# Re-plan of how score masking is shared among PE, GpSimd and VectorE, with the neighbour masks, the V evacuation and the order of the attention tail rescheduled by hand

A Trainium2 kernel in raw Bass, reviewed for correctness before it was run.

## The reference

~~~python
import numpy as np
import jax
import jax.numpy as jnp
def _softmax(x, axis=-1):
    return jax.nn.softmax(x, axis=axis)
def _gelu(x):
    return jax.nn.gelu(x, approximate=True)
def _silu(x):
    return jax.nn.silu(x)
def _sigmoid(x):
    return jax.nn.sigmoid(x)
def _layernorm(x, axis=-1, eps=1e-05):
    m = jnp.mean(x, axis=axis, keepdims=True)
    v = jnp.var(x, axis=axis, keepdims=True)
    return (x - m) / jnp.sqrt(v + eps)
def _scatter_add(tgt, idx, src, axis=0):
    return tgt.at[idx].add(src)
def _segment_sum(src, seg, n):
    return jax.ops.segment_sum(src, seg, n)
kernel_name = 'mk_adj_preln_d1_adj_r2_3db841'
def setup_inputs(seed: int=0):
    np.random.seed(seed)
    _w = jnp.asarray
    def _rec_inputs():
        import jax
        import jax.numpy as jnp
        _gk = jax.random.key(seed)
        x = -0.001547 + 1.001 * jax.random.normal(jax.random.fold_in(_gk, 1), (512, 128), jnp.float32)
        _a = jax.random.bernoulli(jax.random.fold_in(_gk, 2), 0.00390625, (512, 512))
        _a = jnp.logical_or(_a, jnp.swapaxes(_a, -1, -2))
        _a = jnp.logical_or(_a, jnp.eye(512, dtype=bool))
        adj = _a.astype(jnp.int32)
        return (x, adj)
    x, adj = _rec_inputs()
    def _L0_gnn_setup():
        import jax, jax.numpy as jnp
        import numpy as np
        BT, BN, D, H = (512, 512, 128, 8)
        DH = D // H
        key = jax.random.key(seed)
        ks = jax.random.split(key, 16)
        s = 1.0 / np.sqrt(D)
        return {'h_target': jax.random.normal(ks[0], (BT, D), jnp.float32), 'h_neigh': jax.random.normal(ks[1], (BN, D), jnp.float32), 'adjacency': jax.random.randint(ks[2], (BT, BN), 0, 2, jnp.int32), 'edge_types': jax.random.randint(ks[3], (BT, BN), 0, 2, jnp.int32), 'Wq': jax.random.normal(ks[4], (D, D), jnp.float32) * s, 'bq': jnp.zeros((D,), jnp.float32), 'Wk': jax.random.normal(ks[5], (D, D), jnp.float32) * s, 'bk': jnp.zeros((D,), jnp.float32), 'Wv': jax.random.normal(ks[6], (D, D), jnp.float32) * s, 'bv': jnp.zeros((D,), jnp.float32), 'Wo': jax.random.normal(ks[7], (D, D), jnp.float32) * s, 'bo': jnp.zeros((D,), jnp.float32), 'E': jax.random.normal(ks[8], (2, D), jnp.float32)}
    _L0_gnn_all = _L0_gnn_setup()
    _L0_gnn_in = {k: v for k, v in _L0_gnn_all.items() if k in ('h_neigh', 'Wq', 'bq', 'Wk', 'bk', 'Wv', 'bv', 'Wo', 'bo', 'E')}
    del _L0_gnn_all
    return {'x': x, 'adj': adj, 'L0_gnn_h_neigh': _L0_gnn_in['h_neigh'], 'L0_gnn_Wq': _L0_gnn_in['Wq'], 'L0_gnn_bq': _L0_gnn_in['bq'], 'L0_gnn_Wk': _L0_gnn_in['Wk'], 'L0_gnn_bk': _L0_gnn_in['bk'], 'L0_gnn_Wv': _L0_gnn_in['Wv'], 'L0_gnn_bv': _L0_gnn_in['bv'], 'L0_gnn_Wo': _L0_gnn_in['Wo'], 'L0_gnn_bo': _L0_gnn_in['bo'], 'L0_gnn_E': _L0_gnn_in['E']}
def reference(x, adj, L0_gnn_h_neigh, L0_gnn_Wq, L0_gnn_bq, L0_gnn_Wk, L0_gnn_bk, L0_gnn_Wv, L0_gnn_bv, L0_gnn_Wo, L0_gnn_bo, L0_gnn_E):
    import jax
    import jax.numpy as jnp
    def _L0_gnn_ref(h_target, h_neigh, adjacency, edge_types, Wq, bq, Wk, bk, Wv, bv, Wo, bo, E):
        import jax, jax.numpy as jnp
        import numpy as np
        BT, BN, D, H = (512, 512, 128, 8)
        DH = D // H
        Bt, d = h_target.shape
        Bn = h_neigh.shape[0]
        msg = h_neigh[None, :, :] + E[edge_types]
        q = (h_target @ Wq.T + bq).reshape(Bt, H, DH)
        k = (msg @ Wk.T + bk).reshape(Bt, Bn, H, DH)
        v = (msg @ Wv.T + bv).reshape(Bt, Bn, H, DH)
        scores = jnp.einsum('bhd,bnhd->bhn', q, k) / np.sqrt(DH).astype(np.float32)
        mask = adjacency[:, None, :] == 0
        scores = jnp.where(mask, jnp.float32(-1000000000.0), scores)
        attn = jax.nn.softmax(scores, axis=-1)
        attn = jnp.where(mask, jnp.float32(0.0), attn)
        out = jnp.einsum('bhn,bnhd->bhd', attn, v).reshape(Bt, d)
        return out @ Wo.T + bo
    h = jnp.maximum(_layernorm(x, axis=-1), 0.0)
    x = x + _L0_gnn_ref(h, L0_gnn_h_neigh, adj, adj, L0_gnn_Wq, L0_gnn_bq, L0_gnn_Wk, L0_gnn_bk, L0_gnn_Wv, L0_gnn_bv, L0_gnn_Wo, L0_gnn_bo, L0_gnn_E)
    return x
_drawn_inputs = setup_inputs
def setup_inputs(seed=0):
    import zlib
    import numpy as np
    out = dict(_drawn_inputs(seed))
    spreads = {'L0_gnn_bq': (0.0, 0.368),
     'L0_gnn_bk': (0.0, 0.8),
     'L0_gnn_bv': (0.0, 0.1),
     'L0_gnn_bo': (0.0, 0.1)}
    factors = {}
    for name, (base, spread) in spreads.items():
        noise = np.random.default_rng([zlib.crc32(name.encode()), seed]).standard_normal(out[name].shape)
        drawn = base * np.exp(spread * noise) if base else spread * noise
        out[name] = jnp.asarray(drawn.astype(out[name].dtype))
    for name, factor in factors.items():
        out[name] = (out[name] * factor).astype(out[name].dtype)
    return out
~~~

## The kernel before

This version passed the check below.

~~~python
from contextlib import ExitStack
import concourse.bass as bass
from concourse import mybir
B, N, D, H = 512, 512, 128, 8
DH = D // H
P = 128
BT, NT = B // P, N // P
PARTS, SLOTS = 3, 6
SLOT_PARTS = {"q": (0, 0, 1, 1, 0, 2), "k": (0, 1, 0, 1, 2, 0)}
HOME = {"q": (0, 2, 5), "k": (0, 1, 4)}
SIDE = {"q": 0, "k": 1}
PAIR_ROWS = DH * SLOTS
MAX_ROWS = 2
STACK = PAIR_ROWS + MAX_ROWS
G = 2
HG = H // G
CT = P // HG
MASKED = -(2.0**30)
FLOOR = -(2.0**29)
TINY = 1e-30
EPS = 1e-5
A_BANKS = (0, 3, 4)
A_AHEAD = 8
B_BANKS = (1, 2, 6)
ACC_BANK, MAX_BANK, MISC_BANK = 5, 7, 4
K_BANK, Q_BANKS, HT_BANKS, V_BANK = 0, (1, 2), (3, 4), 5
PICK_BANK = {"k": 6, "q": 7}
WARM_BANK, FILL_BANK = 5, 2
POOL_TILE = 2
ORDER = [(h, t) for h in range(H - 2) for t in range(NT)] + [(h, t) for t in range(NT) for h in (H - 2, H - 1)]
AT = {tile: k for k, tile in enumerate(ORDER)}
ON_DVE = [(5, 0), (5, 2), (6, 0), (7, 0), (7, 1), (6, 2), (7, 2)]
LIVE_TILES = (1, 3)
ON_POOL = [(h, t) for h, t in ORDER if h < H - 2 and t in LIVE_TILES] + [(H - 2, 1)]
FIRST_PV_AT = (20, 21, 22, 23)
LAST_PV_AT = 29
def a_tiles_before(k):
    return min(H * BT, A_AHEAD + -(-(5 * (k + 1)) // 4))
def count_upto(tiles, tile):
    return tiles.index(tile) + 1
PIECES = ((0, 2), (2, BT - 2))
HALVES = 2
HB = B // HALVES
HT = BT // HALVES
TAIL_ACC, TAIL_SUMS, TAIL_SPREAD, TAIL_OUT = (0, 3), (4, 6), (1, 2), (5, 7)
WARM_UP = 10
KEEP_WARM = 1
def gnn_kernel(nc, x_in, adj_b, adj_n, pack_k, pack_w, bias_rows, out):
    f32, bf16, i32 = mybir.dt.float32, mybir.dt.bfloat16, mybir.dt.int32
    ACT = mybir.ActivationFunctionType
    ALU = mybir.AluOpType
    ctx = ExitStack()
    with ctx:
        def sb(name, shape, dt=f32):
            return ctx.enter_context(nc.sbuf_tensor(name, shape, dt))
        def sem(name):
            return ctx.enter_context(nc.semaphore(name))
        xt = sb("xt", [P, BT, D])
        xn = sb("xn", [P, BT, D])
        stats = sb("stats", [P, BT, 6])
        mean_var = sb("mean_var", [P, BT, 2])
        std = sb("std", [P, BT])
        rstd = sb("rstd", [P, BT])
        eps = sb("eps", [P, 1])
        warm = sb("warm", [P, 1])
        warm2 = sb("warm2", [P, 1])
        hT = sb("hT", [P, B])
        pk = sb("pk", [P, N + D + 4])
        hnT, wkT = pk[:, 0:N], pk[:, N:N + D]
        bq_col, bk_col, e1_col = (pk[:, N + D + i:N + D + i + 1] for i in range(3))
        pw = sb("pw", [P, 4 * D])
        wqT, wvT = pw[:, 0:D], pw[:, D:2 * D]
        brow = sb("brow", [P, 2 * D])
        bv_row, bo_row = brow[:, 0:D], brow[:, D:2 * D]
        msgT = sb("msgT", [P, N])
        split = sb("split", [P, SLOTS, 2, B], bf16)
        stack = sb("stack", [P, H, 2, B], bf16)
        adj_b_sb = sb("adj_b_sb", [P, BT * N], i32)
        adj_n_sb = sb("adj_n_sb", [P, NT * B], i32)
        mask_b = sb("mask_b", [P, BT, N], bf16)
        mask_n = sb("mask_n", [P, NT, B], bf16)
        V = sb("V", [P, NT, H, CT])
        masked_scores = sb("masked_scores", [P, len(A_BANKS), N], bf16)
        live = sb("live", [P, len(LIVE_TILES), B], i32)
        masked_n = sb("masked_n", [P, len(ON_DVE), B])
        row_max = sb("row_max", [P, H, BT])
        max_parts = sb("max_parts", [P, H, BT, MAX_ROWS], bf16)
        prob = sb("prob", [P, H, NT, B])
        ident = sb("ident", [P, P])
        ident16 = sb("ident16", [P, P], bf16)
        minus16 = sb("minus16", [P, P], bf16)
        ones = sb("ones", [P, 512], bf16)
        pick = {"q": sb("q_pick", [P, PARTS, PAIR_ROWS], bf16), "k": sb("k_pick", [P, PARTS, PAIR_ROWS], bf16)}
        pick_sum = sb("pick_sum", [P, HG])
        U = sb("U", [P, G, B])
        recip = sb("recip", [P, G, BT * HG])
        tiny = sb("tiny", [P, 1])
        ctxT = sb("ctxT", [P, G, B])
        resid = sb("resid", [P, BT, D])
        y = sb("y", [P, BT, D])
        ps = ctx.enter_context(nc.psum_tensor("ps", [P, 8, 512], f32))
        x_loaded, pk_loaded, pw_loaded, rows_loaded = (
            sem("x_loaded"), sem("pk_loaded"), sem("pw_loaded"), sem("rows_loaded"))
        adj_b_loaded, adj_n_loaded, ones_loaded = sem("adj_b_loaded"), sem("adj_n_loaded"), sem("ones_loaded")
        stacked = [sem(f"stacked{h}") for h in range(H)]
        stored = [sem(f"stored{i}") for i in range(HALVES)]
        eps_set, idents_zero, idents_ready, pick_ready, v_ones = (
            sem("eps_set"), sem("idents_zero"), sem("idents_ready"), sem("pick_ready"), sem("v_ones"))
        msg_ready, stats_ready, mean_ready, std_ready, rstd_ready, xn_ready = (
            sem("msg_ready"), sem("stats_ready"), sem("mean_ready"), sem("std_ready"), sem("rstd_ready"),
            sem("xn_ready"))
        xT_ready = [sem(f"xT_ready{i}") for i in range(HALVES)]
        hT_ready = [sem(f"hT_ready{i}") for i in range(HALVES)]
        k_projected, k_part_ready, k_part_taken, k_copied = (
            sem("k_projected"), sem("k_part_ready"), sem("k_part_taken"), sem("k_copied"))
        q_projected = [sem(f"q_projected{i}") for i in range(HALVES)]
        q_part_ready = [sem(f"q_part_ready{i}") for i in range(HALVES)]
        q_part_taken = [sem(f"q_part_taken{i}") for i in range(HALVES)]
        q_copied = sem("q_copied")
        picked = {"q": sem("q_picked"), "k": sem("k_picked")}
        pick_placed = {"q": sem("q_pick_placed"), "k": sem("k_pick_placed")}
        ones_set, picks_zero, picks_set = sem("ones_set"), sem("picks_zero"), sem("picks_set")
        v_projected, v_ready = sem("v_projected"), sem("v_ready")
        mask_b_ready, mask_n_ready, mask_b_pool_ready, last_mask_n_ready = (
            sem("mask_b_ready"), sem("mask_n_ready"), sem("mask_b_pool_ready"), sem("last_mask_n_ready"))
        live_ready, cut_done = sem("live_ready"), sem("cut_done")
        masked_ready = sem("masked_ready")
        scores_b, max_found, high_ready, max_split, max_turned, max_placed = (
            sem("scores_b"), sem("max_found"), sem("high_ready"), sem("max_split"), sem("max_turned"),
            sem("max_placed"))
        scores_n, exp_done, pv_done, u_ready = sem("scores_n"), sem("exp_done"), sem("pv_done"), sem("u_ready")
        sums_turned, tiny_ready, recip_ready, recip_spread, ctx_ready = (
            sem("sums_turned"), sem("tiny_ready"), sem("recip_ready"), sem("recip_spread"), sem("ctx_ready"))
        out_projected, resid_ready, y_ready = sem("out_projected"), sem("resid_ready"), sem("y_ready")
        block = ctx.enter_context(nc.Block())
        @block.sync
        def _(sp):
            sp.dma_start(xt[:, :, :], x_in).then_inc(x_loaded, 16)
            sp.dma_start(pw[:, :], pack_w).then_inc(pw_loaded, 16)
            sp.dma_start(brow[:, :], bias_rows.to_broadcast([P, 2 * D])).then_inc(rows_loaded, 16)
            sp.wait_ge(ones_set, 1)
            sp.dma_start(stack[PAIR_ROWS:STACK, :, SIDE["k"], :],
                         ones[0:MAX_ROWS, :].rearrange("p (h n) -> p h n", h=1).to_broadcast([MAX_ROWS, H, N])
                         ).then_inc(ones_loaded, 16)
            sp.wait_ge(k_part_ready, PARTS)
            sp.wait_ge(k_copied, 2)
            for i in range(HALVES):
                sp.wait_ge(q_part_ready[i], PARTS)
            sp.wait_ge(q_copied, 2)
            for h in range(1, H):
                sp.dma_start(stack[0:PAIR_ROWS, h, :, :], split[h:P:H, :, :, :]).then_inc(stacked[h], 16)
            sp.wait_ge(y_ready, 1)
            sp.dma_start(out[:, 0:PIECES[0][1] * D], y[:, 0:PIECES[0][1], :]).then_inc(stored[0], 16)
            sp.wait_ge(stored[0], 16)
        @block.gpsimd
        def _(pool):
            nc.gpsimd.memset(eps[:, :], EPS).then_inc(eps_set, 1)
            nc.gpsimd.memset(ident16[:, :], 0.0)
            nc.gpsimd.memset(ident[:, :], 0.0)
            nc.gpsimd.memset(minus16[:, :], 0.0)
            nc.gpsimd.memset(pick_sum[:, :], 0.0).then_inc(idents_zero, 1)
            pool.wait_ge(idents_zero, 1)
            for m, value in ((ident16, 1.0), (ident, 1.0), (minus16, -1.0)):
                nc.gpsimd.affine_select(out=m[:, :], in_=m[:, :], compare_op=ALU.not_equal, fill=value, base=0,
                                        pattern=[[-1, P]], channel_multiplier=1).then_inc(idents_ready, 1)
            nc.gpsimd.affine_select(out=pick_sum[:, :], in_=pick_sum[:, :], compare_op=ALU.not_equal, fill=1.0,
                                    base=-DH, pattern=[[-CT, HG]], channel_multiplier=1).then_inc(pick_ready, 1)
            nc.gpsimd.memset(V[:, :, :, :], 1.0).then_inc(v_ones, 1)
            nc.gpsimd.memset(tiny[:, :], TINY).then_inc(tiny_ready, 1)
            pool.wait_ge(tiny_ready, 1)
            for j in range(HG):
                nc.gpsimd.memset(tiny[j * CT:j * CT + DH, :], 0.0).then_inc(tiny_ready, 1)
            pool.wait_ge(tiny_ready, 1 + HG)
            pool.wait_ge(adj_b_loaded, 16)
            for t in range(POOL_TILE, BT):
                nc.gpsimd.tensor_scalar(mask_b[:, t, :], adj_b_sb[:, t * N:(t + 1) * N], 0.0, MASKED,
                                        ALU.is_equal, ALU.mult).then_inc(mask_b_pool_ready, 1)
            def split_max(h):
                pool.wait_ge(max_found, (h + 1) * BT)
                nc.gpsimd.tensor_copy(max_parts[:, h, :, 0], row_max[:, h, :]).then_inc(high_ready, 1)
                pool.wait_ge(high_ready, h + 1)
                nc.gpsimd.tensor_tensor(max_parts[:, h, :, 1], row_max[:, h, :], max_parts[:, h, :, 0],
                                        ALU.subtract).then_inc(max_split, 1)
            def cut(h, t):
                pool.wait_ge(exp_done, AT[h, t] + 1)
                bits = prob[:, h, t, :].bitcast(i32)
                nc.gpsimd.tensor_tensor(bits, bits, live[:, LIVE_TILES.index(t), :], ALU.mult).then_inc(cut_done, 1)
            pool.wait_ge(x_loaded, 16)
            pool.wait_ge(rows_loaded, 16)
            nc.gpsimd.tensor_tensor(resid[:, :, :], xt[:, :, :],
                                    bo_row.rearrange("p (t c) -> p t c", t=1).to_broadcast([P, BT, D]),
                                    ALU.add).then_inc(resid_ready, 1)
            split_max(0)
            split_max(1)
            pool.wait_ge(live_ready, 1)
            for h in range(H - 2):
                cut(h, 1)
                split_max(h + 2)
                cut(h, 3)
            cut(H - 2, 1)
        @block.scalar
        def _(act):
            act.dma_start(pk[:, :], pack_k).then_inc(pk_loaded, 16)
            act.dma_start(adj_b_sb[:, :], adj_b).then_inc(adj_b_loaded, 16)
            act.dma_start(adj_n_sb[:, :], adj_n).then_inc(adj_n_loaded, 16)
            act.wait_ge(eps_set, 1)
            nc.scalar.activation(warm[:, :], eps[:, :], ACT.Sqrt)
            act.wait_ge(pk_loaded, 16)
            nc.scalar.activation(msgT[:, :], hnT, ACT.Identity, bias=e1_col).then_inc(msg_ready, 1)
            act.wait_ge(mean_ready, 1)
            nc.scalar.activation(std[:, :], mean_var[:, :, 1], ACT.Sqrt, bias=eps[:, :]).then_inc(std_ready, 1)
            def take_k_part(n):
                if n == 0:
                    act.wait_ge(k_projected, 1)
                else:
                    act.wait_ge(k_part_taken, n)
                nc.scalar.activation(split[:, HOME["k"][n], SIDE["k"], :], ps[:, K_BANK, :], ACT.Identity,
                                     bias=bk_col).then_inc(k_part_ready, 1)
            def take_q_part(n):
                if n == 0:
                    act.wait_ge(q_projected[0], 1)
                else:
                    act.wait_ge(q_part_taken[0], n)
                nc.scalar.activation(split[:, HOME["q"][n], SIDE["q"], 0:HB], ps[:, Q_BANKS[0], 0:HB], ACT.Identity,
                                     bias=bq_col).then_inc(q_part_ready[0], 1)
            take_k_part(0)
            act.wait_ge(xT_ready[1], 1)
            nc.scalar.activation(hT[:, HB:B], ps[:, HT_BANKS[1], 0:HB], ACT.Relu).then_inc(hT_ready[1], 1)
            take_k_part(1)
            take_q_part(0)
            take_k_part(2)
            take_q_part(1)
            take_q_part(2)
            act.wait_ge(picked["k"], 1)
            nc.scalar.activation(stack[0:PAIR_ROWS, 0, SIDE["k"], :], ps[0:PAIR_ROWS, PICK_BANK["k"], :],
                                 ACT.Copy).then_inc(pick_placed["k"], 1)
            nc.scalar.activation(warm2[:, :], eps[:, :], ACT.Exp)
            def place_max(h):
                act.wait_ge(max_turned, h + 1)
                nc.scalar.activation(stack[PAIR_ROWS:STACK, h, SIDE["q"], :], ps[PAIR_ROWS:STACK, MAX_BANK, :],
                                     ACT.Copy).then_inc(max_placed, 1)
            place_max(0)
            for k, (h, t) in enumerate(ORDER):
                if k == FIRST_PV_AT[-1] + 4:
                    act.wait_ge(pv_done, 1)
                    act.wait_ge(tiny_ready, 1 + HG)
                    nc.scalar.activation(U[:, 0, :], ps[:, ACC_BANK, :], ACT.Identity,
                                         bias=tiny[:, :]).then_inc(u_ready, 1)
                if (h, t) in ON_DVE:
                    act.wait_ge(masked_ready, count_upto(ON_DVE, (h, t)))
                    scores = masked_n[:, ON_DVE.index((h, t)), :]
                else:
                    act.wait_ge(scores_n, k + 1)
                    scores = ps[:, B_BANKS[k % len(B_BANKS)], :]
                nc.scalar.activation(prob[:, h, t, :], scores, ACT.Exp, scale=DH ** -0.5).then_inc(exp_done, 1)
                if t == 1 and h < H - 2:
                    place_max(h + 1)
                if (h, t) == (H - 3, NT - 1):
                    place_max(H - 1)
            for i, (first, tiles) in enumerate(PIECES):
                act.wait_ge(pv_done, 2 + i)
                nc.scalar.activation(U[:, 1, first * P:(first + tiles) * P], ps[:, TAIL_ACC[i], 0:tiles * P],
                                     ACT.Identity, bias=tiny[:, :]).then_inc(u_ready, 1)
            act.wait_ge(y_ready, 2)
            act.dma_start(out[:, PIECES[1][0] * D:BT * D], y[:, PIECES[1][0]:BT, :]).then_inc(stored[1], 16)
            act.wait_ge(stored[1], 16)
        @block.vector
        def _(dve):
            nc.vector.memset(ones[:, :], 1.0).then_inc(ones_set, 1)
            nc.vector.memset(pick["q"][:, :, :], 0.0).then_inc(picks_zero, 1)
            nc.vector.memset(pick["k"][:, :, :], 0.0).then_inc(picks_zero, 1)
            dve.wait_ge(picks_zero, 2)
            dve.wait_ge(idents_ready, 1)
            head_0 = ident16[:, 0:D:H]
            for name in ("q", "k"):
                for slot in range(SLOTS):
                    last = nc.vector.tensor_copy(
                        pick[name][:, SLOT_PARTS[name][slot], slot:PAIR_ROWS:SLOTS], head_0)
            last.then_inc(picks_set, 1)
            dve.wait_ge(x_loaded, 16)
            for t in range(BT):
                last = nc.vector.bn_stats(stats[:, t, :], xt[:, t, :])
            last.then_inc(stats_ready, 1)
            dve.wait_ge(stats_ready, 1)
            for t in range(BT):
                last = nc.vector.bn_aggr(mean_var[:, t, :], stats[:, t, :])
            last.then_inc(mean_ready, 1)
            dve.wait_ge(std_ready, 1)
            nc.vector.reciprocal(rstd[:, :], std[:, :]).then_inc(rstd_ready, 1)
            dve.wait_ge(mean_ready, 1)
            dve.wait_ge(rstd_ready, 1)
            for t in range(BT):
                nc.vector.tensor_scalar(xn[:, t, :], xt[:, t, :], mean_var[:, t, 0:1], rstd[:, t:t + 1],
                                        ALU.subtract, ALU.mult).then_inc(xn_ready, 1)
            def copy_slots(name, n, ready):
                home = HOME[name][n]
                others = [s for s in range(SLOTS) if SLOT_PARTS[name][s] == n and s != home]
                step = 3 if len(others) > 1 else 1
                nc.vector.tensor_copy(
                    split[:, others[0]:others[-1] + 1:step, SIDE[name], :],
                    split[:, home:home + 1, SIDE[name], :].to_broadcast([P, len(others), B])).then_inc(ready, 1)
            def take_q_part(n):
                if n == 0:
                    dve.wait_ge(q_projected[1], 1)
                else:
                    dve.wait_ge(q_part_taken[1], n)
                nc.vector.tensor_scalar(split[:, HOME["q"][n], SIDE["q"], HB:B], ps[:, Q_BANKS[1], 0:HB], bq_col, None,
                                        ALU.add).then_inc(q_part_ready[1], 1)
            def make_mask_b(t):
                dve.wait_ge(adj_b_loaded, 16)
                nc.vector.tensor_scalar(mask_b[:, t, :], adj_b_sb[:, t * N:(t + 1) * N], 0.0, MASKED,
                                        ALU.is_equal, ALU.mult).then_inc(mask_b_ready, 1)
            dve.wait_ge(xT_ready[0], 1)
            nc.vector.tensor_scalar(hT[:, 0:HB], ps[:, HT_BANKS[0], 0:HB], 0.0, None, ALU.max).then_inc(hT_ready[0], 1)
            dve.wait_ge(k_part_ready, 1)
            copy_slots("k", 0, k_copied)
            take_q_part(0)
            dve.wait_ge(k_part_ready, 2)
            copy_slots("k", 1, k_copied)
            make_mask_b(0)
            take_q_part(1)
            dve.wait_ge(q_part_ready[0], 1)
            dve.wait_ge(q_part_ready[1], 1)
            copy_slots("q", 0, q_copied)
            take_q_part(2)
            dve.wait_ge(q_part_ready[0], 2)
            dve.wait_ge(q_part_ready[1], 2)
            copy_slots("q", 1, q_copied)
            make_mask_b(1)
            dve.wait_ge(picked["q"], 1)
            nc.vector.tensor_copy(stack[0:PAIR_ROWS, 0, SIDE["q"], :], ps[0:PAIR_ROWS, PICK_BANK["q"], :]).then_inc(
                pick_placed["q"], 1)
            dve.wait_ge(v_projected, 2)
            dve.wait_ge(v_ones, 1)
            dve.wait_ge(rows_loaded, 16)
            for t in range(NT):
                nc.vector.tensor_tensor(
                    V[:, t, :, 0:DH], ps[:, V_BANK, t * D:(t + 1) * D].rearrange("p (h d) -> p h d", h=H),
                    bv_row.rearrange("p (h d) -> p h d", h=H), ALU.add).then_inc(v_ready, 1)
            def find_max(h, t):
                k = h * BT + t
                if h == 0 and t >= POOL_TILE:
                    dve.wait_ge(mask_b_pool_ready, t + 1 - POOL_TILE)
                dve.wait_ge(scores_b, k + 1)
                nc.vector.tensor_tensor_reduce(
                    out=masked_scores[:, k % len(A_BANKS), :], in0=ps[:, A_BANKS[k % len(A_BANKS)], :], in1=mask_b[:, t, :],
                    scale=1.0, scalar=FLOOR, op0=ALU.add, op1=ALU.max,
                    accum_out=row_max[:, h, t:t + 1]).then_inc(max_found, 1)
            dve.wait_ge(mask_b_ready, POOL_TILE)
            for t in range(BT):
                find_max(0, t)
            dve.wait_ge(adj_n_loaded, 16)
            adj_tiles = adj_n_sb[:, :].rearrange("p (t b) -> p t b", b=B)
            nc.vector.tensor_scalar(mask_n[:, 0:NT:2, :], adj_tiles[:, 0:NT:2, :], 0.0, MASKED, ALU.is_equal,
                                    ALU.mult).then_inc(mask_n_ready, 1)
            nc.vector.tensor_scalar(live[:, :, :], adj_tiles[:, 1:NT:2, :], 0.0, None, ALU.not_equal).then_inc(
                live_ready, 1)
            for h in range(1, H):
                for t in range(BT):
                    find_max(h, t)
            def invert_sums(step, bank, g, first, tiles):
                at = slice(first * HG, (first + tiles) * HG)
                dve.wait_ge(sums_turned, step + 1)
                nc.vector.reciprocal(recip[:, g, at], ps[:, bank, at]).then_inc(recip_ready, 1)
            def normalise(step, bank, g, first, tiles):
                at = slice(first * P, (first + tiles) * P)
                dve.wait_ge(recip_spread, step + 1)
                nc.vector.tensor_tensor(ctxT[:, g, at], ps[:, bank, at], U[:, g, at], ALU.mult).then_inc(ctx_ready, 1)
            def mask_scores(h, t):
                k = AT[h, t]
                dve.wait_ge(scores_n, k + 1)
                nc.vector.tensor_tensor(masked_n[:, ON_DVE.index((h, t)), :], ps[:, B_BANKS[k % len(B_BANKS)], :],
                                        mask_n[:, t, :], ALU.add).then_inc(masked_ready, 1)
            nc.vector.tensor_scalar(mask_n[:, 1:NT:2, :], adj_tiles[:, 1:NT:2, :], 0.0, MASKED, ALU.is_equal,
                                    ALU.mult).then_inc(last_mask_n_ready, 1)
            dve.wait_ge(mask_n_ready, 1)
            dve.wait_ge(last_mask_n_ready, 1)
            for h, t in ON_DVE:
                mask_scores(h, t)
            invert_sums(0, MISC_BANK, 0, 0, BT)
            normalise(0, MISC_BANK, 0, 0, BT)
            invert_sums(1, TAIL_SUMS[0], 1, *PIECES[0])
            def finish(i):
                tiles = slice(PIECES[i][0], sum(PIECES[i]))
                dve.wait_ge(resid_ready, 1)
                dve.wait_ge(out_projected, 1 + i)
                nc.vector.tensor_tensor(y[:, tiles, :],
                                        ps[:, TAIL_OUT[i], :].rearrange("p (t c) -> p t c", t=BT)[:, tiles, :],
                                        resid[:, tiles, :], ALU.add).then_inc(y_ready, 1)
            normalise(1, TAIL_SPREAD[0], 1, *PIECES[0])
            invert_sums(2, TAIL_SUMS[1], 1, *PIECES[1])
            normalise(2, TAIL_SPREAD[1], 1, *PIECES[1])
            finish(0)
            finish(1)
        @block.tensor
        def _(pe):
            pe.wait_ge(ones_set, 1)
            for _ in range(WARM_UP):
                nc.tensor.matmul(ps[:, WARM_BANK, :], ones[:, 0:P], ones[:, :], start=True, stop=True)
            pe.wait_ge(msg_ready, 1)
            nc.tensor.matmul(ps[:, K_BANK, :], wkT, msgT[:, :], start=True, stop=False,
                             skip_group_check=True).then_inc(k_projected, 1)
            pe.wait_ge(idents_ready, 3)
            for i in range(HALVES):
                for t in range(HT * i, HT * (i + 1)):
                    pe.wait_ge(xn_ready, t + 1)
                    last = nc.tensor.transpose(ps[:, HT_BANKS[i], (t % HT) * P:(t % HT + 1) * P], xn[:, t, :],
                                               ident[:, :])
                last.then_inc(xT_ready[i], 1)
            def take_k_away(n):
                pe.wait_ge(k_part_ready, n + 1)
                nc.tensor.matmul(ps[:, K_BANK, :], minus16[:, :], split[:, HOME["k"][n], SIDE["k"], :], start=False,
                                 stop=n == PARTS - 2, skip_group_check=True).then_inc(k_part_taken, 1)
            def take_q_away(n):
                for i in range(HALVES):
                    pe.wait_ge(q_part_ready[i], n + 1)
                    nc.tensor.matmul(ps[:, Q_BANKS[i], 0:HB], minus16[:, :],
                                     split[:, HOME["q"][n], SIDE["q"], i * HB:(i + 1) * HB], start=False,
                                     stop=n == PARTS - 2, skip_group_check=True).then_inc(q_part_taken[i], 1)
            def pick_head_0(name):
                for n in range(PARTS):
                    last = nc.tensor.matmul(ps[0:PAIR_ROWS, PICK_BANK[name], :], pick[name][:, n, :],
                                            split[:, HOME[name][n], SIDE[name], :], start=n == 0, stop=n == PARTS - 1)
                last.then_inc(picked[name], 1)
            def project_v(tiles):
                for t in tiles:
                    last = nc.tensor.matmul(ps[:, V_BANK, t * D:(t + 1) * D], msgT[:, t * P:(t + 1) * P], wvT,
                                            start=True, stop=True)
                last.then_inc(v_projected, 1)
            take_k_away(0)
            pe.wait_ge(pw_loaded, 16)
            for i in range(HALVES):
                pe.wait_ge(hT_ready[i], 1)
                nc.tensor.matmul(ps[:, Q_BANKS[i], 0:HB], wqT, hT[:, i * HB:(i + 1) * HB], start=True, stop=False,
                                 skip_group_check=True).then_inc(q_projected[i], 1)
            take_k_away(1)
            project_v((0, 1))
            take_q_away(0)
            project_v((2, 3))
            pe.wait_ge(picks_set, 1)
            pe.wait_ge(k_part_ready, PARTS)
            take_q_away(1)
            pick_head_0("k")
            for i in range(HALVES):
                pe.wait_ge(q_part_ready[i], PARTS)
            pick_head_0("q")
            def score_by_target(h, t):
                k = h * BT + t
                if t == 0 and h >= 1:
                    pe.wait_ge(stacked[h], 16)
                if k >= len(A_BANKS):
                    pe.wait_ge(max_found, k + 1 - len(A_BANKS))
                nc.tensor.matmul(ps[:, A_BANKS[k % len(A_BANKS)], :], stack[0:PAIR_ROWS, h, SIDE["q"], t * P:(t + 1) * P],
                                 stack[0:PAIR_ROWS, h, SIDE["k"], :], start=True, stop=True).then_inc(scores_b, 1)
            def turn_max(h):
                pe.wait_ge(max_split, h + 1)
                if h >= 1:
                    pe.wait_ge(max_placed, h)
                for t in range(BT):
                    last = nc.tensor.matmul(ps[PAIR_ROWS:STACK, MAX_BANK, t * P:(t + 1) * P], max_parts[:, h, t, :],
                                            minus16[:, :], start=True, stop=True)
                last.then_inc(max_turned, 1)
            def score_by_neighbour(h, t):
                k = AT[h, t]
                bank = ps[:, B_BANKS[k % len(B_BANKS)], :]
                if k >= len(B_BANKS):
                    before = ORDER[k - len(B_BANKS)]
                    if before in ON_DVE:
                        pe.wait_ge(masked_ready, count_upto(ON_DVE, before))
                    else:
                        pe.wait_ge(exp_done, AT[before] + 1)
                mask_added = (h, t) not in ON_POOL and (h, t) not in ON_DVE
                if mask_added:
                    if k == 0:
                        pe.wait_ge(mask_n_ready, 1)
                    if t == NT - 1:
                        pe.wait_ge(last_mask_n_ready, 1)
                    nc.tensor.matmul(bank, ident16[:, :], mask_n[:, t, :], start=True, stop=False)
                if t == 0:
                    pe.wait_ge(max_placed, h + 1)
                nc.tensor.matmul(bank, stack[0:STACK, h, SIDE["k"], t * P:(t + 1) * P], stack[0:STACK, h, SIDE["q"], :],
                                 start=not mask_added, stop=True).then_inc(scores_n, 1)
            def wait_for_prob(g, t):
                heads = range(g * HG, (g + 1) * HG)
                pe.wait_ge(exp_done, max(AT[h, t] for h in heads) + 1)
                cuts = [count_upto(ON_POOL, (h, t)) for h in heads if (h, t) in ON_POOL]
                if cuts:
                    pe.wait_ge(cut_done, max(cuts))
            def first_product_with_v(t):
                wait_for_prob(0, t)
                for j in range(HG):
                    last = nc.tensor.matmul(ps[j * CT:(j + 1) * CT, ACC_BANK, :], V[:, t, j, :], prob[:, j, t, :],
                                            start=t == 0, stop=t == NT - 1, tile_position=(0, j * CT))
                if t == NT - 1:
                    last.then_inc(pv_done, 1)
            def last_product_with_v(i, t):
                wait_for_prob(1, t)
                first, tiles = PIECES[i]
                for j in range(HG):
                    last = nc.tensor.matmul(ps[j * CT:(j + 1) * CT, TAIL_ACC[i], 0:tiles * P], V[:, t, HG + j, :],
                                            prob[:, HG + j, t, first * P:(first + tiles) * P], start=t == 0,
                                            stop=t == NT - 1, tile_position=(0, j * CT))
                if t == NT - 1:
                    last.then_inc(pv_done, 1)
            def turn_sums(step, bank, g, first, tiles):
                pe.wait_ge(u_ready, step + 1)
                for t in range(first, first + tiles):
                    last = nc.tensor.matmul(ps[:, bank, t * HG:(t + 1) * HG], U[:, g, t * P:(t + 1) * P],
                                            pick_sum[:, :], start=True, stop=True)
                last.then_inc(sums_turned, 1)
            def spread_recip(step, bank, g, first, tiles):
                pe.wait_ge(recip_ready, step + 1)
                for t in range(first, first + tiles):
                    for j in range(HG):
                        last = nc.tensor.matmul(
                            ps[j * CT:(j + 1) * CT, bank, t * P:(t + 1) * P],
                            recip[:, g, t * HG + j:t * HG + j + 1].to_broadcast([P, CT]), ident[:, :],
                            start=True, stop=True, tile_position=(0, j * CT))
                last.then_inc(recip_spread, 1)
            def project_out(i, g):
                pe.wait_ge(ctx_ready, 1 if g == 0 else 2 + i)
                first, tiles = PIECES[i]
                for t in range(first, first + tiles):
                    last = nc.tensor.matmul(ps[:, TAIL_OUT[i], t * D:(t + 1) * D], ctxT[:, g, t * P:(t + 1) * P],
                                            pw[:, (2 + g) * D:(3 + g) * D], start=g == 0 and t == first, stop=g == G - 1,
                                            skip_group_check=True)
                if g == G - 1:
                    last.then_inc(out_projected, 1)
            pe.wait_ge(pick_placed["k"], 1)
            pe.wait_ge(pick_placed["q"], 1)
            for k in range(A_AHEAD):
                score_by_target(k // BT, k % BT)
                if k == BT + 2:
                    turn_max(0)
                for _ in range(KEEP_WARM):
                    nc.tensor.matmul(ps[:, FILL_BANK, :], ident16[:, :], ones[:, :], start=True, stop=True)
            pe.wait_ge(ones_loaded, 16)
            pe.wait_ge(pick_ready, 1)
            pe.wait_ge(v_ready, NT)
            sent = A_AHEAD
            for k, (h, t) in enumerate(ORDER):
                while sent < a_tiles_before(k):
                    score_by_target(sent // BT, sent % BT)
                    sent += 1
                score_by_neighbour(h, t)
                if t == NT - 2 and h < H - 2:
                    turn_max(h + 1)
                if (h, t) == (H - 3, NT - 1):
                    turn_max(H - 1)
                if k in FIRST_PV_AT:
                    first_product_with_v(FIRST_PV_AT.index(k))
                if k == LAST_PV_AT - 1:
                    turn_sums(0, MISC_BANK, 0, 0, BT)
                if k == LAST_PV_AT:
                    pe.wait_ge(max_found, H * BT)
                    last_product_with_v(0, 0)
                    last_product_with_v(1, 0)
            for t in range(1, NT - 1):
                for i in range(len(PIECES)):
                    last_product_with_v(i, t)
                if t == 1:
                    spread_recip(0, MISC_BANK, 0, 0, BT)
            pe.wait_ge(max_placed, H)
            project_out(0, 0)
            project_out(1, 0)
            last_product_with_v(0, NT - 1)
            last_product_with_v(1, NT - 1)
            turn_sums(1, TAIL_SUMS[0], 1, *PIECES[0])
            spread_recip(1, TAIL_SPREAD[0], 1, *PIECES[0])
            turn_sums(2, TAIL_SUMS[1], 1, *PIECES[1])
            spread_recip(2, TAIL_SPREAD[1], 1, *PIECES[1])
            project_out(0, 1)
            project_out(1, 1)
def kernel(x, adj, L0_gnn_h_neigh, L0_gnn_Wq, L0_gnn_bq, L0_gnn_Wk, L0_gnn_bk, L0_gnn_Wv, L0_gnn_bv, L0_gnn_Wo,
           L0_gnn_bo, L0_gnn_E):
    import numpy as np
    import concourse.bacc as bacc
    from concourse.bass_utils import run_bass_kernel_spmd
    x, adj, hn = np.asarray(x), np.asarray(adj), np.asarray(L0_gnn_h_neigh)
    Wq, Wk, Wv, Wo = (np.asarray(w) for w in (L0_gnn_Wq, L0_gnn_Wk, L0_gnn_Wv, L0_gnn_Wo))
    bq, bk, bv, bo = (np.asarray(b) for b in (L0_gnn_bq, L0_gnn_bk, L0_gnn_bv, L0_gnn_bo))
    E = np.asarray(L0_gnn_E)
    def by_dim(w):
        return w.reshape(H, DH, -1).transpose(1, 0, 2).reshape(D, -1)
    wo = np.zeros((G, HG, CT, D), Wo.dtype)
    wo[:, :, :DH] = Wo.T.reshape(G, HG, DH, D)
    cols = [by_dim(bq), by_dim(bk), E[1][:, None], np.zeros((D, 1), E.dtype)]
    arrays = {
        "x_dram": x.reshape(P, BT * D),
        "adj_b_dram": adj.reshape(P, BT * N),
        "adj_n_dram": adj.reshape(P, BT, NT, P).transpose(3, 2, 1, 0).reshape(P, NT * B),
        "pack_k_dram": np.concatenate([hn.T, by_dim(Wk).T, *cols], axis=1),
        "pack_w_dram": np.concatenate([by_dim(Wq).T, Wv.T, *wo.reshape(G, P, D)], axis=1),
        "bias_rows_dram": np.concatenate([bv, bo])[None],
    }
    arrays = {n: np.ascontiguousarray(a) for n, a in arrays.items()}
    nc = bacc.Bacc("TRN2", target_bir_lowering=False, num_devices=1)
    args = [nc.dram_tensor(n, a.shape, mybir.dt.from_np(a.dtype), kind="ExternalInput").ap() for n, a in arrays.items()]
    out = nc.dram_tensor("out_dram", (P, BT * D), mybir.dt.float32, kind="ExternalOutput").ap()
    gnn_kernel(nc, *args, out)
    r = run_bass_kernel_spmd(nc, [arrays], core_ids=[0])
    return r.results[0]["out_dram"].reshape(B, D)
~~~

## The change

The change balances the masking of the neighbour-major score tiles across three engines. Nine tiles are cut after the exponential on GpSimd, the last ten are masked on VectorE on the way out of PSUM, and the other thirteen take the mask through an identity matmul. GpSimd now builds two of the four neighbour masks and VectorE the other two, while the evacuation of V and the residual add move off the start-up path. The end of the PE and ScalarE streams is written out step by step, so that products with V fill the gaps between the last score tiles.

~~~diff
--- before.py
+++ after.py
@@ -28,15 +28,14 @@
 WARM_BANK, FILL_BANK = 5, 2
 POOL_TILE = 2
 ORDER = [(h, t) for h in range(H - 2) for t in range(NT)] + [(h, t) for t in range(NT) for h in (H - 2, H - 1)]
 AT = {tile: k for k, tile in enumerate(ORDER)}
-ON_DVE = [(5, 0), (5, 2), (6, 0), (7, 0), (7, 1), (6, 2), (7, 2)]
 LIVE_TILES = (1, 3)
-ON_POOL = [(h, t) for h, t in ORDER if h < H - 2 and t in LIVE_TILES] + [(H - 2, 1)]
-FIRST_PV_AT = (20, 21, 22, 23)
-LAST_PV_AT = 29
+ON_POOL = [(0, 1), (0, 3), (1, 1), (2, 1), (2, 3), (3, 1), (4, 1), (4, 3), (5, 1)]
+ON_DVE = ORDER[22:]
+ON_PE = [tile for tile in ORDER if tile not in ON_POOL and tile not in ON_DVE]
 def a_tiles_before(k):
-    return min(H * BT, A_AHEAD + -(-(5 * (k + 1)) // 4))
+    return min(H * BT, A_AHEAD + (12 * (k + 1)) // 11)
 def count_upto(tiles, tile):
     return tiles.index(tile) + 1
 PIECES = ((0, 2), (2, BT - 2))
 HALVES = 2
@@ -120,10 +119,10 @@
         picked = {"q": sem("q_picked"), "k": sem("k_picked")}
         pick_placed = {"q": sem("q_pick_placed"), "k": sem("k_pick_placed")}
         ones_set, picks_zero, picks_set = sem("ones_set"), sem("picks_zero"), sem("picks_set")
         v_projected, v_ready = sem("v_projected"), sem("v_ready")
-        mask_b_ready, mask_n_ready, mask_b_pool_ready, last_mask_n_ready = (
-            sem("mask_b_ready"), sem("mask_n_ready"), sem("mask_b_pool_ready"), sem("last_mask_n_ready"))
+        mask_b_ready, mask_b_pool_ready, mask_n_pool_ready, mask_n_dve_ready = (
+            sem("mask_b_ready"), sem("mask_b_pool_ready"), sem("mask_n_pool_ready"), sem("mask_n_dve_ready"))
         live_ready, cut_done = sem("live_ready"), sem("cut_done")
         masked_ready = sem("masked_ready")
         scores_b, max_found, high_ready, max_split, max_turned, max_placed = (
             sem("scores_b"), sem("max_found"), sem("high_ready"), sem("max_split"), sem("max_turned"),
@@ -174,8 +173,12 @@
             pool.wait_ge(adj_b_loaded, 16)
             for t in range(POOL_TILE, BT):
                 nc.gpsimd.tensor_scalar(mask_b[:, t, :], adj_b_sb[:, t * N:(t + 1) * N], 0.0, MASKED,
                                         ALU.is_equal, ALU.mult).then_inc(mask_b_pool_ready, 1)
+            pool.wait_ge(adj_n_loaded, 16)
+            for t in (0, 2):
+                nc.gpsimd.tensor_scalar(mask_n[:, t, :], adj_n_sb[:, t * B:(t + 1) * B], 0.0, MASKED,
+                                        ALU.is_equal, ALU.mult).then_inc(mask_n_pool_ready, 1)
             def split_max(h):
                 pool.wait_ge(max_found, (h + 1) * BT)
                 nc.gpsimd.tensor_copy(max_parts[:, h, :, 0], row_max[:, h, :]).then_inc(high_ready, 1)
                 pool.wait_ge(high_ready, h + 1)
@@ -184,21 +187,31 @@
             def cut(h, t):
                 pool.wait_ge(exp_done, AT[h, t] + 1)
                 bits = prob[:, h, t, :].bitcast(i32)
                 nc.gpsimd.tensor_tensor(bits, bits, live[:, LIVE_TILES.index(t), :], ALU.mult).then_inc(cut_done, 1)
+            split_max(0)
+            split_max(1)
+            pool.wait_ge(live_ready, 1)
+            cut(0, 1)
+            split_max(2)
+            cut(0, 3)
+            cut(1, 1)
+            split_max(3)
+            cut(2, 1)
+            split_max(4)
+            cut(2, 3)
+            cut(3, 1)
+            split_max(5)
+            cut(4, 1)
+            split_max(6)
+            split_max(7)
+            cut(4, 3)
+            cut(5, 1)
             pool.wait_ge(x_loaded, 16)
             pool.wait_ge(rows_loaded, 16)
             nc.gpsimd.tensor_tensor(resid[:, :, :], xt[:, :, :],
                                     bo_row.rearrange("p (t c) -> p t c", t=1).to_broadcast([P, BT, D]),
                                     ALU.add).then_inc(resid_ready, 1)
-            split_max(0)
-            split_max(1)
-            pool.wait_ge(live_ready, 1)
-            for h in range(H - 2):
-                cut(h, 1)
-                split_max(h + 2)
-                cut(h, 3)
-            cut(H - 2, 1)
         @block.scalar
         def _(act):
             act.dma_start(pk[:, :], pack_k).then_inc(pk_loaded, 16)
             act.dma_start(adj_b_sb[:, :], adj_b).then_inc(adj_b_loaded, 16)
@@ -239,25 +252,29 @@
                 act.wait_ge(max_turned, h + 1)
                 nc.scalar.activation(stack[PAIR_ROWS:STACK, h, SIDE["q"], :], ps[PAIR_ROWS:STACK, MAX_BANK, :],
                                      ACT.Copy).then_inc(max_placed, 1)
             place_max(0)
-            for k, (h, t) in enumerate(ORDER):
-                if k == FIRST_PV_AT[-1] + 4:
-                    act.wait_ge(pv_done, 1)
-                    act.wait_ge(tiny_ready, 1 + HG)
-                    nc.scalar.activation(U[:, 0, :], ps[:, ACC_BANK, :], ACT.Identity,
-                                         bias=tiny[:, :]).then_inc(u_ready, 1)
-                if (h, t) in ON_DVE:
-                    act.wait_ge(masked_ready, count_upto(ON_DVE, (h, t)))
-                    scores = masked_n[:, ON_DVE.index((h, t)), :]
-                else:
-                    act.wait_ge(scores_n, k + 1)
-                    scores = ps[:, B_BANKS[k % len(B_BANKS)], :]
-                nc.scalar.activation(prob[:, h, t, :], scores, ACT.Exp, scale=DH ** -0.5).then_inc(exp_done, 1)
-                if t == 1 and h < H - 2:
-                    place_max(h + 1)
-                if (h, t) == (H - 3, NT - 1):
-                    place_max(H - 1)
+            def exponentials(first, last):
+                for k in range(first, last + 1):
+                    h, t = ORDER[k]
+                    if (h, t) in ON_DVE:
+                        act.wait_ge(masked_ready, count_upto(ON_DVE, (h, t)))
+                        scores = masked_n[:, ON_DVE.index((h, t)), :]
+                    else:
+                        act.wait_ge(scores_n, k + 1)
+                        scores = ps[:, B_BANKS[k % len(B_BANKS)], :]
+                    nc.scalar.activation(prob[:, h, t, :], scores, ACT.Exp, scale=DH ** -0.5).then_inc(exp_done, 1)
+                    if k < 20 and t == 1:
+                        place_max(h + 1)
+            exponentials(0, 21)
+            place_max(6)
+            exponentials(22, 23)
+            place_max(7)
+            exponentials(24, 26)
+            act.wait_ge(pv_done, 1)
+            act.wait_ge(tiny_ready, 1 + HG)
+            nc.scalar.activation(U[:, 0, :], ps[:, ACC_BANK, :], ACT.Identity, bias=tiny[:, :]).then_inc(u_ready, 1)
+            exponentials(27, 31)
             for i, (first, tiles) in enumerate(PIECES):
                 act.wait_ge(pv_done, 2 + i)
                 nc.scalar.activation(U[:, 1, first * P:(first + tiles) * P], ps[:, TAIL_ACC[i], 0:tiles * P],
                                      ACT.Identity, bias=tiny[:, :]).then_inc(u_ready, 1)
@@ -329,15 +346,8 @@
             make_mask_b(1)
             dve.wait_ge(picked["q"], 1)
             nc.vector.tensor_copy(stack[0:PAIR_ROWS, 0, SIDE["q"], :], ps[0:PAIR_ROWS, PICK_BANK["q"], :]).then_inc(
                 pick_placed["q"], 1)
-            dve.wait_ge(v_projected, 2)
-            dve.wait_ge(v_ones, 1)
-            dve.wait_ge(rows_loaded, 16)
-            for t in range(NT):
-                nc.vector.tensor_tensor(
-                    V[:, t, :, 0:DH], ps[:, V_BANK, t * D:(t + 1) * D].rearrange("p (h d) -> p h d", h=H),
-                    bv_row.rearrange("p (h d) -> p h d", h=H), ALU.add).then_inc(v_ready, 1)
             def find_max(h, t):
                 k = h * BT + t
                 if h == 0 and t >= POOL_TILE:
                     dve.wait_ge(mask_b_pool_ready, t + 1 - POOL_TILE)
@@ -346,17 +356,30 @@
                     out=masked_scores[:, k % len(A_BANKS), :], in0=ps[:, A_BANKS[k % len(A_BANKS)], :], in1=mask_b[:, t, :],
                     scale=1.0, scalar=FLOOR, op0=ALU.add, op1=ALU.max,
                     accum_out=row_max[:, h, t:t + 1]).then_inc(max_found, 1)
             dve.wait_ge(mask_b_ready, POOL_TILE)
+            adj_tiles = adj_n_sb[:, :].rearrange("p (t b) -> p t b", b=B)
+            def make_mask_n(t):
+                nc.vector.tensor_scalar(mask_n[:, t, :], adj_tiles[:, t, :], 0.0, MASKED, ALU.is_equal,
+                                        ALU.mult).then_inc(mask_n_dve_ready, 1)
             for t in range(BT):
                 find_max(0, t)
             dve.wait_ge(adj_n_loaded, 16)
-            adj_tiles = adj_n_sb[:, :].rearrange("p (t b) -> p t b", b=B)
-            nc.vector.tensor_scalar(mask_n[:, 0:NT:2, :], adj_tiles[:, 0:NT:2, :], 0.0, MASKED, ALU.is_equal,
-                                    ALU.mult).then_inc(mask_n_ready, 1)
             nc.vector.tensor_scalar(live[:, :, :], adj_tiles[:, 1:NT:2, :], 0.0, None, ALU.not_equal).then_inc(
                 live_ready, 1)
-            for h in range(1, H):
+            for t in range(BT):
+                find_max(1, t)
+            make_mask_n(3)
+            for t in range(BT):
+                find_max(2, t)
+            dve.wait_ge(v_projected, 2)
+            dve.wait_ge(v_ones, 1)
+            dve.wait_ge(rows_loaded, 16)
+            for t in range(NT):
+                nc.vector.tensor_tensor(
+                    V[:, t, :, 0:DH], ps[:, V_BANK, t * D:(t + 1) * D].rearrange("p (h d) -> p h d", h=H),
+                    bv_row.rearrange("p (h d) -> p h d", h=H), ALU.add).then_inc(v_ready, 1)
+            for h in range(3, H):
                 for t in range(BT):
                     find_max(h, t)
             def invert_sums(step, bank, g, first, tiles):
                 at = slice(first * HG, (first + tiles) * HG)
@@ -370,15 +393,16 @@
                 k = AT[h, t]
                 dve.wait_ge(scores_n, k + 1)
                 nc.vector.tensor_tensor(masked_n[:, ON_DVE.index((h, t)), :], ps[:, B_BANKS[k % len(B_BANKS)], :],
                                         mask_n[:, t, :], ALU.add).then_inc(masked_ready, 1)
-            nc.vector.tensor_scalar(mask_n[:, 1:NT:2, :], adj_tiles[:, 1:NT:2, :], 0.0, MASKED, ALU.is_equal,
-                                    ALU.mult).then_inc(last_mask_n_ready, 1)
-            dve.wait_ge(mask_n_ready, 1)
-            dve.wait_ge(last_mask_n_ready, 1)
-            for h, t in ON_DVE:
+            make_mask_n(1)
+            dve.wait_ge(mask_n_dve_ready, 2)
+            dve.wait_ge(mask_n_pool_ready, 2)
+            for h, t in ON_DVE[:7]:
                 mask_scores(h, t)
             invert_sums(0, MISC_BANK, 0, 0, BT)
+            for h, t in ON_DVE[7:]:
+                mask_scores(h, t)
             normalise(0, MISC_BANK, 0, 0, BT)
             invert_sums(1, TAIL_SUMS[0], 1, *PIECES[0])
             def finish(i):
                 tiles = slice(PIECES[i][0], sum(PIECES[i]))
@@ -459,28 +483,27 @@
                 for t in range(BT):
                     last = nc.tensor.matmul(ps[PAIR_ROWS:STACK, MAX_BANK, t * P:(t + 1) * P], max_parts[:, h, t, :],
                                             minus16[:, :], start=True, stop=True)
                 last.then_inc(max_turned, 1)
-            def score_by_neighbour(h, t):
-                k = AT[h, t]
+            def score_by_neighbour(k):
+                h, t = ORDER[k]
                 bank = ps[:, B_BANKS[k % len(B_BANKS)], :]
                 if k >= len(B_BANKS):
                     before = ORDER[k - len(B_BANKS)]
                     if before in ON_DVE:
                         pe.wait_ge(masked_ready, count_upto(ON_DVE, before))
                     else:
                         pe.wait_ge(exp_done, AT[before] + 1)
-                mask_added = (h, t) not in ON_POOL and (h, t) not in ON_DVE
-                if mask_added:
-                    if k == 0:
-                        pe.wait_ge(mask_n_ready, 1)
-                    if t == NT - 1:
-                        pe.wait_ge(last_mask_n_ready, 1)
+                if (h, t) in ON_PE:
+                    if h == 0:
+                        pe.wait_ge(mask_n_pool_ready, t // 2 + 1)
+                    elif t == NT - 1:
+                        pe.wait_ge(mask_n_dve_ready, 1)
                     nc.tensor.matmul(bank, ident16[:, :], mask_n[:, t, :], start=True, stop=False)
                 if t == 0:
                     pe.wait_ge(max_placed, h + 1)
                 nc.tensor.matmul(bank, stack[0:STACK, h, SIDE["k"], t * P:(t + 1) * P], stack[0:STACK, h, SIDE["q"], :],
-                                 start=not mask_added, stop=True).then_inc(scores_n, 1)
+                                 start=(h, t) not in ON_PE, stop=True).then_inc(scores_n, 1)
             def wait_for_prob(g, t):
                 heads = range(g * HG, (g + 1) * HG)
                 pe.wait_ge(exp_done, max(AT[h, t] for h in heads) + 1)
                 cuts = [count_upto(ON_POOL, (h, t)) for h in heads if (h, t) in ON_POOL]
@@ -535,37 +558,47 @@
                 for _ in range(KEEP_WARM):
                     nc.tensor.matmul(ps[:, FILL_BANK, :], ident16[:, :], ones[:, :], start=True, stop=True)
             pe.wait_ge(ones_loaded, 16)
             pe.wait_ge(pick_ready, 1)
-            pe.wait_ge(v_ready, NT)
             sent = A_AHEAD
-            for k, (h, t) in enumerate(ORDER):
+            for k in range(22):
                 while sent < a_tiles_before(k):
                     score_by_target(sent // BT, sent % BT)
                     sent += 1
-                score_by_neighbour(h, t)
-                if t == NT - 2 and h < H - 2:
-                    turn_max(h + 1)
-                if (h, t) == (H - 3, NT - 1):
-                    turn_max(H - 1)
-                if k in FIRST_PV_AT:
-                    first_product_with_v(FIRST_PV_AT.index(k))
-                if k == LAST_PV_AT - 1:
-                    turn_sums(0, MISC_BANK, 0, 0, BT)
-                if k == LAST_PV_AT:
-                    pe.wait_ge(max_found, H * BT)
-                    last_product_with_v(0, 0)
-                    last_product_with_v(1, 0)
-            for t in range(1, NT - 1):
-                for i in range(len(PIECES)):
-                    last_product_with_v(i, t)
-                if t == 1:
-                    spread_recip(0, MISC_BANK, 0, 0, BT)
+                score_by_neighbour(k)
+                if k < 20 and k % NT == NT - 2:
+                    turn_max(k // NT + 1)
+            score_by_neighbour(22)
+            pe.wait_ge(v_ready, NT)
+            first_product_with_v(0)
+            turn_max(6)
+            score_by_neighbour(23)
+            first_product_with_v(1)
+            score_by_neighbour(24)
+            first_product_with_v(2)
+            turn_max(7)
+            first_product_with_v(3)
+            score_by_neighbour(25)
+            score_by_neighbour(26)
+            score_by_neighbour(27)
+            pe.wait_ge(max_found, H * BT)
+            last_product_with_v(0, 0)
+            last_product_with_v(1, 0)
+            turn_sums(0, MISC_BANK, 0, 0, BT)
+            score_by_neighbour(28)
+            score_by_neighbour(29)
+            last_product_with_v(0, 1)
+            last_product_with_v(1, 1)
+            score_by_neighbour(30)
+            score_by_neighbour(31)
+            spread_recip(0, MISC_BANK, 0, 0, BT)
+            last_product_with_v(0, 2)
+            last_product_with_v(1, 2)
             pe.wait_ge(max_placed, H)
             project_out(0, 0)
             project_out(1, 0)
-            last_product_with_v(0, NT - 1)
-            last_product_with_v(1, NT - 1)
+            last_product_with_v(0, 3)
+            last_product_with_v(1, 3)
             turn_sums(1, TAIL_SUMS[0], 1, *PIECES[0])
             spread_recip(1, TAIL_SPREAD[0], 1, *PIECES[0])
             turn_sums(2, TAIL_SUMS[1], 1, *PIECES[1])
             spread_recip(2, TAIL_SPREAD[1], 1, *PIECES[1])
~~~

## The check

The check is the build for the chip, then a run in the instruction-level simulator with its race detector on. The run must end, and the outputs must be finite and agree with the reference within bounds. The ways it can end:

A. it passes
B. a data race: two accesses to the same memory (SBUF, PSUM or DRAM) that nothing orders, a PSUM bank conflict among them
C. a semaphore race: a wait that different increments can meet, or an increment or clear that is not ordered with a wait and can change what the wait sees
D. deadlock or hang: instructions wait on each other for ever, whether the build finds the cycle, the simulator stops, or the run times out
E. NaN or inf turns up in an output or on the way
F. wrong values: finite, but they differ from the reference by more than the check allows
G. a read of memory that was never written or still holds another tile's data, or an access out of bounds
H. the build refuses the kernel: no space, an operand or instruction that the hardware rules do not allow, or a check of the builder such as low-precision accumulation
I. the chip stops the program with an error

## The review, before the run

**Tile partition.** `ON_POOL` holds k = 1, 3, 5, 9, 11, 13, 17, 19, 21. `ON_DVE = ORDER[22:]` holds k = 22..31, and `ON_PE` holds the remaining 13. That makes 32 tiles with no overlap. Every `ON_POOL` tile has t = 1 or 3, so `LIVE_TILES.index(t)` is valid. The GpSimd `cut` calls follow the list order, so `count_upto(ON_POOL, ...)` matches `cut_done`: 6 for the first group at t=1, 5 at t=3, then 9 and 8 for the second group.

**`mask_n`.** GpSimd writes t=0 and then t=2 after `adj_n_loaded`. VectorE writes t=3 and then t=1.
- PE waits `mask_n_pool_ready, t // 2 + 1`, which is 1 for (0,0) and 2 for (0,2). Later heads inherit this through program order.
- (1,3) and (3,3) wait `mask_n_dve_ready, 1`, and t=3 is the first VectorE increment. No t=1 tile is in `ON_PE`.
- VectorE waits for 2 and 2 before `mask_scores`. Each semaphore has one incrementing engine, in order.

**Score banks 1, 2, 6.** The wait before reuse is `masked_ready` if the tile three back is in `ON_DVE`, else `exp_done`. k=24 waits exp 22, k=25 waits masked 1, and k=31 waits masked 7. The tail reuses bank 1 (k=30), bank 2 (k=31) and bank 6 (k=29). By then PE has waited `exp_done` 32, and exp 31 itself waited `masked_ready` 10, so the VectorE reads are ordered.

**Banks 5, 4, 7, 0, 3.** V now stays in bank 5 until after head 2's maxima. PE's next write there is `first_product_with_v(0)`, behind `pe.wait_ge(v_ready, NT)`; the warm-up came earlier and the fill matmuls use bank 2. `project_out(0, 0)` overwrites bank 5 after `u_ready` 1. Banks 0, 3 and 4 are taken after `max_found` 32. The later use of bank 4, by `turn_sums(1)`, follows `ctx_ready` 1. Bank 7 follows `max_placed` 8.

**Score supply.** `a_tiles_before` gives 9 at k=0, 20 at k=10, 30 at k=20 and 32 at k=21, so the 22-trip loop sends all 32 tiles.

**Deadlock, the least trusted place.** GpSimd interleaves `split_max` and `cut`.
- `split_max(2)` needs tile 11, sent at k=3, and its consumer `turn_max(2)` is at k=6.
- `split_max(3)` needs tile 15 (k=7) for k=10.
- `split_max(4)` needs tile 19 (k=10) for k=14.
- `split_max(5)` needs tile 23 (k=14) and follows `cut(3, 1)` at exp 14; its consumer is at k=18.
- `split_max(7)` needs `max_found` 32. VectorE reaches that without any wait on the tail.

ScalarE calls `place_max(1..5)` after k = 1, 5, 9, 13, 17. Each needs a `turn_max` that PE issues one score tile later, and that tile's bank is already free. `place_max(6)` follows exp 21 and `place_max(7)` follows exp 23. PE issues `turn_max(6)` before score 23 and `turn_max(7)` before score 25, the first to need `max_placed` 8.

In the tail, `turn_sums(0)` needs `u_ready`, which follows exp 26 and so masked 5. All of this lies before score 28. VectorE's seventh masked tile is k=28, after which `invert_sums(0)` finds its sums already turned. `spread_recip(0)` precedes `project_out(0, 0)`, which waits for `normalise(0)` after masked tile 31. No cycle remains.

**V and residual.** V's writes still wait `v_projected`, `v_ones` and `rows_loaded`. `finish` still waits `resid_ready`.

**Space.** `masked_n` grows from 7 to 10 slots, or 20480 bytes per partition. The sum of all tensors is about 180 KB. The Trainium skill's SBUF page gives about 208 KiB usable.

**Numerics.** The post-exponential cut now covers a subset of the earlier tiles. Tiles that moved use the additive -2^30, whose scaled exponential is zero. Live positions add 0.

**Names.** `FIRST_PV_AT`, `LAST_PV_AT`, `mask_n_ready` and `last_mask_n_ready` have no remaining uses. `adj_tiles` is defined before its first use.

Chances: A 93, B 2, C 1, D 2, E 0.3, F 0.7, G 0.3, H 0.5, I 0.2.

Forecast: A

## The result

The version passed the check. It also gave the right result on a Trainium2 chip.

## An earlier try

An earlier version of this change deadlocked:

~~~text
DeadlockException: Deadlock detected!
simulate(): machine quiescent with 18 timeline(s) still parked — deadlock:
  core 0 I-150: parked on SemWait { wait: SyncWait { sync_type: semaphore, id: 160, ant_name: Some("max_found"), wait_mode: sem_ge_imm, wait_value: Some(32), wait_reg: None }, receive_overhead_ns: 35 }
  core 0 I-152: parked on DeviceAcquire { device: Engine { engine: Pool, component: WAIT_STAGE }, role: OTHER, parts: DeviceParts { mask: 65535, mode: 0 } }
  core 0 I-154: parked on DeviceAcquire { device: Engine { engine: Pool, component: WAIT_STAGE }, role: OTHER, parts: DeviceParts { mask: 65535, mode: 0 } }
  core 0 I-156: parked on DeviceAcquire { device: Engine { engine: Pool, component: WAIT_STAGE }, role: OTHER, parts: DeviceParts { mask: 65535, mode: 0 } }
  core 0 I-158: parked on DeviceAcquire { device: Engine { engine: Pool, component: WAIT_STAGE }, role: OTHER, parts: DeviceParts { mask: 65535, mode: 0 } }
  core 0 I-247: parked on SemWait { wait: SyncWait { sync_type: semaphore, id: 158, ant_name: Some("masked_ready"), wait_mode: sem_ge_imm, wait_value: Some(1), wait_reg: None }, receive_overhead_ns: 8 }
[cut]
~~~

From that version to this one:

~~~diff
--- before.py
+++ after.py
@@ -34,7 +34,7 @@
 ON_DVE = ORDER[22:]
 ON_PE = [tile for tile in ORDER if tile not in ON_POOL and tile not in ON_DVE]
 def a_tiles_before(k):
-    return min(H * BT, A_AHEAD + (17 * (k + 1)) // 16)
+    return min(H * BT, A_AHEAD + (12 * (k + 1)) // 11)
 def count_upto(tiles, tile):
     return tiles.index(tile) + 1
 PIECES = ((0, 2), (2, BT - 2))
~~~

## Why

**Supply of target-major tiles.** This place decided the result. In the new PE stream, `score_by_target` runs for the first 8 tiles (`for k in range(A_AHEAD)`), and afterwards only inside `for k in range(22)`, under `while sent < a_tiles_before(k)`. Nothing after that loop sends one.

The present rate is `A_AHEAD + (12 * (k + 1)) // 11`. At the last trip, k=21, it gives 8 + 264 // 11 = 32, so all 32 tiles go out with none to spare.

The earlier try had `(17 * (k + 1)) // 16`. At k=21 that gives 8 + 374 // 16 = 31, so tile 31 was never issued. A loop going on to k=22 would have reached 8 + 391 // 16 = 32, but `score_by_neighbour(22)` is now written out after the loop and sends nothing.

The stall spreads in code order as follows.
- VectorE's last `find_max` waits `scores_b` 32 and `max_found` stays at 31.
- GpSimd's `split_max(7)` stands before `cut(4, 3)` and waits `max_found` 32. The printed I-150 waits for exactly that value, and Pool entries are parked on the wait stage.
- VectorE's `mask_scores` calls stand after every `find_max`, so `masked_ready` stays 0.
- ScalarE's first exponential of an `ON_DVE` tile, k=22, waits `masked_ready` 1, which is the value printed for I-247.
- PE passes score 24 and stops in `turn_max(7)`, which waits `max_split` 8.

The holder is therefore an increment that no instruction makes, not a circle of waits. The one-line change of rate removed the deadlock.

**V in bank 5.** VectorE now adds the bias to V after head 2's maxima, and PE's next write to that bank is behind `pe.wait_ge(v_ready, NT)`. That wait moved from before the 22-trip loop to after `score_by_neighbour(22)`. Left in its old place, PE would have waited for V before sending tile 8, while VectorE needs tiles 8 to 11 before it writes V: a deadlock (not run). Without the wait, the order would still follow from PE's own waits: `score_by_target` of tile 15 waits `max_found` 13, and VectorE issues head 3's maxima after the additions to V (not run).

**Neighbour masks.** GpSimd writes t=0 then t=2, and PE waits `pe.wait_ge(mask_n_pool_ready, t // 2 + 1)` in head 0. VectorE writes t=3 first, so `mask_n_dve_ready` 1 means t=3. No t=1 tile is in `ON_PE`. Building t=1 before t=3 would have let that count pass too early (not run).

**Cuts.** `count_upto(ON_POOL, ...)` assumes that GpSimd cuts in list order. The written-out calls keep that order, from (0, 1) to (5, 1). Two swapped calls could let PE read an uncut tile of `prob` (not run).

**Tail.** `turn_max(6)` precedes score 24, which needs `max_placed` 7. `turn_max(7)` precedes score 25, which needs 8. ScalarE calls `place_max(6)` after exponential 21 and `place_max(7)` after exponential 23, and neither exponential needs a later score tile.

**Not settled.** Only the rate was varied between the two runs. The other orderings rest on the pass and on reading. The deadlock list is cut, and it does not name the engines of I-150 and I-247; those come from the trace above.

## On a chip

The simulator pass alone leaves real timing open. Here a chip run is reported with the right result, which settles the values for that run; nothing shown gives a run count or a speed.

## The review in hindsight

The forecast of A was right. The step that decided it is the count under "Score supply": "30 at k=20 and 32 at k=21, so the 22-trip loop sends all 32 tiles." The same count applied to the earlier rate gives 31, which is the deadlock that was printed.

Two weaknesses are real. The review named deadlock as the least trusted place and began there with the interleaving of `split_max` and `cut` on GpSimd, while the supply is a narrow place too: 32 is reached on the very last trip and no code after the loop can make up a missing tile. The review gave that count without saying that it has no slack.

It also checked the moved `pe.wait_ge(v_ready, NT)` only as protection of bank 5. It did not note that the wait had to leave its old place before the loop once V's additions went behind head 2's maxima.

## What to carry to other kernels

When a loop that feeds another engine is shortened or partly written out by hand, evaluate its supply formula at the new last trip and compare the total with the largest count that any wait expects. One missing tile left `max_found` one short here and stopped several engines, although no circle of waits existed. In the deadlock message, look for the wait whose value is the full total, and count whether its increments are all issued.
